# A change to a kernel

A Trainium2 kernel in Tile. Each change is traced through the code before it is run; then its result is given, and at the end why.

## The inputs

From the reference program:

~~~python
kernel_name = 'mk_conv_attn_hybrid_d2_conv_nchw128_c3f0bf'
~~~

The reference program's inputs, by name, type and shape:

~~~text
x: float32 [4, 128, 64, 64]
L0_conv_Wq: float32 [2, 4, 32, 128]
L0_conv_Wk: float32 [2, 4, 32, 128]
L0_conv_Wv: float32 [2, 4, 32, 128]
L0_conv_Wo: float32 [2, 4, 128, 32]
L0_conv_cpe_w: float32 [128, 1, 3, 3]
L0_conv_cpe_b: float32 [128]
L0_conv_ln_g: float32 [1, 128, 1, 1]
L0_conv_ln_b: float32 [1, 128, 1, 1]
L1_attn_W: float32 [384, 128]
L1_attn_b: float32 [384]
L1_ffn_W: float32 [128, 128]
L1_ffn_V: float32 [128, 128]
L1_ffn_gamma: float32 [128]
L1_ffn_beta: float32 [128]
~~~

## The kernel

This version passes the check below. Parts that the changes do not touch are left out, as marked.

~~~python
import math
from contextlib import ExitStack
import concourse.bass as bass
import concourse.tile as tile
from concourse import mybir
from concourse.masks import make_identity
from concourse._compat import with_exitstack
F32 = mybir.dt.float32
BF16 = mybir.dt.bfloat16
AF = mybir.ActivationFunctionType
ALU = mybir.AluOpType
AX = mybir.AxisListType
PSUM = bass.MemoryType.PSUM
ENGINES = [getattr(mybir.EngineType, e) for e in ("PE", "DVE", "Activation", "Pool", "SP")]
P = 128
B, H, W = 4, 64, 64
T = H * W
WS = 16
NB = H // WS
WT = WS * WS
BR, HEADS, HD = 2, 4, 32
KR = 2
BLOCKS = ((0, 6, 0), (6, 10, 4), (10, 16, 8))
BAND = WS * W
NCH = BAND // P
BIG = 1.0e30
LAM = 0.5
SEGS = 128
SEG = T // SEGS
NH = 2 * NB
HSEGS = SEGS // NH
WARM = 11
TOL = 5e-7
TINY, HUGE = 1e-30, 1e30
QROWS = 4
NQT = WS // QROWS
QT = QROWS * WS
QKEY0 = (0, 2, 6, 8)
@with_exitstack
def conv_attn_hybrid(ctx: ExitStack, tc: tile.TileContext, ins: dict, out: bass.AP):
    nc = tc.nc
    fast = ExitStack()
    const = fast.enter_context(tc.tile_pool(name="const", bufs=1))
    dram = fast.enter_context(tc.tile_pool(name="dram", bufs=1, space=bass.MemoryType.DRAM))
    dram4 = fast.enter_context(tc.tile_pool(name="dram4", bufs=4, space=bass.MemoryType.DRAM))
    resd = [dram.tile([P, 2 * NB, BAND // 2], F32, name=f"resd{b}") for b in range(B)]
    def loaded(name, shape, dt=F32, src=None, eng=None):
        t = const.tile(shape, dt, name=name)
        (eng or nc.sync).dma_start(t, ins[name] if src is None else src)
        return t
    ident = const.tile([P, P], F32, name="ident")
    make_identity(nc, ident)
    ones = const.tile([P, P], F32, name="ones")
    nc.vector.memset(ones, 1.0)
    zeros = const.tile([P, P], BF16, name="zeros")
    nc.vector.memset(zeros, 0.0)
    causal = const.tile([P, P], F32, name="causal")
    nc.vector.memset(causal, 1.0)
    nc.gpsimd.affine_select(
        out=causal,
        in_=causal,
        compare_op=ALU.is_ge,
        fill=0.0,
        base=0,
        pattern=[[1, P]],
        channel_multiplier=-1,
    )
    mhalf = const.tile([P, NCH], F32, name="mhalf")
    nc.vector.memset(mhalf, -0.5)
    main, layer0 = ExitStack(), ExitStack()
    p1, p2, p3, px, p6 = (
        main.enter_context(tc.tile_pool(name=name, bufs=bufs, side="right"))
        for name, bufs in (("p1", 1), ("p2", 2), ("p3", 3), ("px", 3), ("p6", 6))
    )
    a1 = layer0.enter_context(tc.tile_pool(name="a1", bufs=1))
    a2 = layer0.enter_context(tc.tile_pool(name="a2", bufs=2))
    ps = main.enter_context(tc.tile_pool(name="ps", bufs=8, space=PSUM))
# ... lines 78 to 80 left out
    def load_head(n):
        b, wi = bands[n]
        heads[n] = a1.tile([P, P], F32, tag="head", name="head")
        nc.sync.dma_start(heads[n], ins["xt"][b, wi, :, 0, :])
    def load(n, pieces=1):
        b, wi = bands[n]
        xin[n] = p3.tile([P, NCH, P], F32, tag="xin", name="xin")
        for k in range(pieces):
            js = slice(k * NCH // pieces, (k + 1) * NCH // pieces)
            nc.sync.dma_start(xin[n][:, js, :], ins["xt"][b, wi, :, js, :])
    load(0, 2)
    load_head(1)
# ... lines 93 to 105 left out
    ab = loaded("ab", [P, 3])
    abv = loaded("abv", [P, P], src=ins["abv"].partition_broadcast(P))
    fwT = loaded("fwT", [P, P])
    fvT = loaded("fvT", [P, P])
    gamma = loaded("gamma", [P, 1])
    beta = loaded("beta", [P, 1])
    ab1 = const.tile([P, 2], F32, name="ab1")
    def prepare():
        rect = math.sqrt(1.0 + LAM * LAM * (BR - 1))
        nc.vector.tensor_scalar(woT[:, 0], woT[:, 0], 1.0 / rect, None, ALU.mult)
        nc.vector.tensor_scalar(woT[:, 1], woT[:, 1], LAM / rect, None, ALU.mult)
        nc.vector.tensor_scalar(ab1, ab[:, :2], 1.0, None, ALU.add)
    dmax = const.tile([P, 16], F32, name="dmax")
    nc.vector.memset(dmax, 1.0)
    dmin = const.tile([P, 16], F32, name="dmin")
    nc.vector.memset(dmin, 1.0)
    v1s = []
    for i in range(2):
        t = const.tile([P, 4, P + 1], F32, name=f"v1_{i}")
        nc.vector.memset(t, 1.0)
        v1s.append(t)
    stats = const.tile([P, B * T // 512, 6], F32, name="stats")
    wx = const.tile([P, B, NH, SEG, HSEGS], F32, name="wx")
    def here():
        return len(nc.cur_bb.bb.instructions)
    first = here()
    def in_order(first):
        before = {}
        for ins in nc.cur_bb.bb.instructions[first:]:
            if ins.engine in ENGINES:
                if ins.engine in before:
                    tc.add_manual_dep(
# ... lines 138 to 145 left out
    def bank():
        return ps.tile([P, 512], F32, tag="bank", name="bank")
    def run(g):
        for _ in g:
            pass
    scale = HD ** -0.5
    def measured(pieces, eps, factors=False):
        n = len(pieces)
        st = p6.tile([P, 4, 6], F32, tag="st", name="st")
        mv = p6.tile([P, 4, 2], F32, tag="mv", name="mv")
        for j, piece in enumerate(pieces):
            nc.vector.bn_stats(st[:, j, :], piece)
        for j in range(n):
            nc.vector.bn_aggr(mv[:, j, :], st[:, j, :])
        if factors:
            both = p6.tile([P, 2, 4], F32, tag="both", name="both")
            rs = both[:, 0, :]
        else:
            rs = p6.tile([P, 4], F32, tag="rs", name="rs")
        nc.gpsimd.tensor_scalar(rs[:, :n], mv[:, :n, 1], eps, 1.0, ALU.add, ALU.mult)
        nc.gpsimd.tensor_tensor(rs[:, :n], rs[:, :n], mhalf[:, :n], ALU.pow)
        if factors:
            nc.gpsimd.tensor_tensor(both[:, 1, :n], mv[:, :n, 0], rs[:, :n], ALU.mult)
            return both
        return pieces, mv, rs
    def normed(found, tiles, tag):
        pieces, mv, rs = found
        xn = tiles.tile([P, 4, P], F32, tag=tag, name=tag)
        for j, piece in enumerate(pieces):
            nc.vector.tensor_scalar(
                xn[:, j, :], piece, mv[:, j, 0:1], rs[:, j : j + 1], ALU.subtract, ALU.mult
            )
        return xn
    def turned(xn, j0, n):
        tps = bank()
        for j in range(n):
            nc.tensor.transpose(tps[:, j * P : (j + 1) * P], xn[:, j0 + j, :], ident)
        return tps
    ypads = {}
    y2s = {}
    def padded(n):
        if n not in ypads:
            ypads[n] = a2.tile([P, WS + 2, W + 2], F32, tag="ypad", name="ypad")
        return ypads[n]
    def edges(n):
        y, wi = ypads[n], bands[n][1]
        below = wi < NB - 1
        ks = slice(1, WS + 1 + below)
        nc.gpsimd.tensor_copy(y[:, ks, 0:1], y[:, ks, 1:2])
        nc.gpsimd.tensor_copy(y[:, ks, W + 1 :], y[:, ks, W : W + 1])
        if wi == 0:
            nc.gpsimd.tensor_copy(y[:, 0, :], y[:, 1, :])
        if below:
            nc.gpsimd.tensor_copy(padded(n + 1)[:, 0, :], y[:, WS, :])
        else:
            nc.gpsimd.tensor_copy(y[:, WS + 1, :], y[:, WS, :])
    class Group:
        def __init__(self, n, j0, j1):
            self.n, self.j0, self.j1, self.k = n, j0, j1, j1 - j0
        def measure(self):
            b, wi = bands[self.n]
            pieces = [
                xin[self.n][:, j, :] if j < NCH else heads.pop(self.n + 1)
                for j in range(self.j0, self.j1)
            ]
            self.both = measured(pieces, 1e-6, True)
            self.small = self.k == 1
            if self.small:
                self.x = a1.tile([P, P], F32, tag="xfs", name="xfs")
            else:
                self.x = a2.tile([P, 4, P], F32, tag="xf", name="xf").rearrange("p j t -> p (j t)")
            nc.sync.dma_start(
                self.x[:, : self.k * P], ins["xc"][b, wi, :, self.j0 * P : self.j1 * P]
            )
        def send(self):
            self.there = dram4.tile([2, P, self.k], F32, tag=f"both_d{self.k}", name="both_d")
            nc.sync.dma_start(self.there.rearrange("f p j -> p f j"), self.both[:, :, : self.k])
        def spread(self):
            self.all = (a1 if self.small else a2).tile(
                [P, 2, P if self.small else 4 * P], F32, tag=f"all{self.small}", name="all"
            )
            nc.sync.dma_start(
                self.all[:, :, : self.k * P],
                self.there.rearrange("f p j -> f (p j)").partition_broadcast(P),
            )
        def scale(self):
            x = self.x[:, : self.k * P]
            nc.gpsimd.tensor_tensor(x, x, self.all[:, 0, : self.k * P], ALU.mult)
            nc.gpsimd.tensor_tensor(x, x, self.all[:, 1, : self.k * P], ALU.subtract)
        def evict(self):
            x = self.x[:, : self.k * P].rearrange("c (r w j) -> c j r w", r=2, w=W)
            def rows(dst, src):
                nc.scalar.activation(
                    dst[:, :, 1 : W + 1].rearrange("c (j r) w -> c j r w", r=src.shape[2]),
                    src,
                    AF.Identity,
                    bias=ln_b,
                    scale=ln_g,
                )
            y, k = padded(self.n), min(self.j1, NCH) - self.j0
            if k:
                rows(y[:, 2 * self.j0 + 1 : 2 * (self.j0 + k) + 1, :], x[:, :k])
# ... lines 248 to 250 left out
    def norm_rows(n):
        b, wi = bands[n]
        y = padded(n)
        below = wi < NB - 1
        first, end = (0 if wi == 0 else 1), NCH + below
        def evict(dst, src):
            nc.scalar.activation(dst, src, AF.Identity, bias=ln_b, scale=ln_g)
        groups = [(0, 4), (4, 8), (8, 9)] if wi == 0 else [(1, 5), (5, end)]
        found, xn = {}, {}
        def measure(g):
            if g < len(groups):
                pieces = [
                    xin[n][:, j, :] if j < NCH else heads.pop(n + 1) for j in range(*groups[g])
                ]
                found[g] = measured(pieces, 1e-6)
        def scale(g):
            if g < len(groups):
                xn[g] = normed(found.pop(g), a2, "xf")
        def turn(g):
            j0, j1 = groups[g]
            rows = turned(xn.pop(g), 0, j1 - j0)[:, : (j1 - j0) * P]
            rows = rows.rearrange("p (r w) -> p r w", w=W)
            k1 = min(2 * j1 + 1, WS + 2)
            evict(y[:, 2 * j0 + 1 : k1, 1 : W + 1], rows[:, : k1 - 2 * j0 - 1, :])
            if j1 > NCH:
                evict(padded(n + 1)[:, 1:3, 1 : W + 1], rows[:, 2 * (NCH - j0) :, :])
        measure(0)
        yield
        measure(1)
        yield
        scale(0)
        yield
        for g in range(len(groups)):
            turn(g)
            scale(g + 1)
            measure(g + 2)
            yield
        edges(n)
    def taps(y2, y, c0, width, each):
        for tap in range(9):
            dy, dx = divmod(tap, 3)
            src = y[:, dy : dy + WS, c0 + dx : c0 + dx + width]
            if tap == 0:
                nc.scalar.activation(y2, src, AF.Identity, bias=cpe_b, scale=cpe_w[:, 0:1])
            else:
                nc.vector.scalar_tensor_tensor(y2, src, cpe_w[:, tap : tap + 1], y2, ALU.mult, ALU.add)
            if tap % each == 0:
                yield
    diag = wx[:, B - 1].rearrange("p n s k -> p (n s k)")[:, : 9 * P]
    diag = diag.rearrange("p (t c) -> p t c", c=P)
    def multiply_first(wj):
        half, k = divmod(wj, 2)
        if k == 0:
            y2s[0, half] = a2.tile([P, 2, WT], F32, tag="y2w", name="y2w")
        y = ypads.pop(0) if wj == NB - 1 else ypads[0]
        cps = bank()[:, :WT]
        for tap in range(9):
            dy, dx = divmod(tap, 3)
            src = y[:, dy : dy + WS, wj * WS + dx : wj * WS + dx + WS]
            nc.tensor.matmul(cps, diag[:, tap, :], src, start=tap == 0, stop=tap == 8)
            if tap == 3:
                yield
        nc.scalar.activation(y2s[0, half][:, k, :], cps, AF.Identity, bias=cpe_b)
    def convolve_first(wj):
        half, k = divmod(wj, 2)
        if k == 0:
            y2s[0, half] = a2.tile([P, 2, WT], F32, tag="y2w", name="y2w")
        y2 = y2s[0, half][:, k, :].rearrange("p (r c) -> p r c", c=WS)
        run(taps(y2, ypads[0], wj * WS, WS, 8))
    def convolve(n, half):
        y = ypads[n] if half == 0 else ypads.pop(n)
        y2 = a1.tile([P, WS, 2 * WS], F32, tag="y2", name="y2")
        yield from taps(y2, y, half * 2 * WS, 2 * WS, 1)
        y2w = a2.tile([P, 2, WT], F32, tag="y2w", name="y2w")
        nc.scalar.copy(
            y2w.rearrange("p n (r c) -> p n r c", c=WS),
            y2.rearrange("p r (n c) -> p n r c", c=WS),
        )
        y2s[n, half] = y2w
    def window_inputs(w, n, wj):
        y2 = y2s[n, wj // 2][:, wj % 2, :]
        for name, wT in (("q", wqT), ("k", wkT)):
# ... lines 333 to 341 left out
            w[name] = a1.tile([P, BR * WT], F32, tag=name, name=name)
            nc.scalar.copy(w[name], pps)
            yield
        vps = bank()
        v_sb = a2.tile([P, 3, BR * P], F32, tag="v_sb", name="v_sb")
        for e in range(2):
# ... lines 348 to 353 left out
            )
        nc.scalar.copy(v_sb[:, 0::2, :], vps.rearrange("p (e t) -> p e t", e=2))
        nc.sync.dma_start(v_sb[:64, 1, :], v_sb[64:, 0, :])
        nc.sync.dma_start(v_sb[64:, 1, :], v_sb[:64, 2, :])
        w["v"] = v_sb
        yield
    pieces = [(br, n) for br in range(BR) for n in range(len(BLOCKS))]
    def spans(br, n):
        r0, r1, key0 = BLOCKS[n]
        return slice(br * WT + r0 * WS, br * WT + r1 * WS), br * WT + key0 * WS
    def logits(w):
# ... lines 365 to 368 left out
        for br, n in pieces:
            cols, k0 = spans(br, n)
            for h in range(HEADS):
                rows = slice(h * HD, (h + 1) * HD)
                nc.tensor.matmul(
                    sps[h][:, cols],
                    w["k"][rows, k0 : k0 + P],
                    w["q"][rows, cols],
                    start=False,
                    stop=(br, n) == pieces[-1],
                )
        for h in range(HEADS):
            es = a2.tile([P, BR * WT], F32, tag=f"es{h}", name=f"es{h}")
            nc.scalar.activation(es, sps[h], AF.Exp, scale=scale)
            w["es", h] = es
    def sums(w):
        dps = bank()
        for h in range(HEADS):
            rows = slice(h * HD, (h + 1) * HD)
            nc.tensor.matmul(dps[rows], ones[:, :HD], w["es", h], start=True, stop=True)
        den = a1.tile([P, BR * WT], F32, tag="den", name="den")
        nc.scalar.copy(den, dps)
        w["dc"] = a2.tile([P, 16], F32, tag="dc", name="dc")
        nc.sync.dma_start(w["dc"], den[::HD, :])
    def inverses(w):
        dc = w["dc"]
        nc.vector.tensor_tensor(dc, dc, pad_c, ALU.add)
        rc = a2.tile([P, 16], F32, tag="rc", name="rc")
        nc.vector.reciprocal(rc, dc)
        nc.vector.tensor_tensor(dmax, dmax, dc, ALU.max)
        nc.vector.tensor_tensor(dmin, dmin, dc, ALU.min)
        rd = dram4.tile([HEADS, BR * WT], F32, tag="rd", name="rd")
        nc.sync.dma_start(rd.rearrange("h (a e) -> (h a) e", e=16), rc)
        w["rd"] = rd
    def to_rows(w):
        w["rden"] = a1.tile([P, BR * WT], F32, tag="rden", name="rden")
        nc.sync.dma_start(w["rden"], w["rd"].unsqueeze(1).to_broadcast([HEADS, HD, BR * WT]))
    def weighted(w):
        ops = bank()
# ... lines 408 to 419 left out
        w["o"] = a1.tile([P, BR * WT], F32, tag="o_sb", name="o_sb")
        nc.scalar.copy(w["o"], ops)
    oTs = {}
    def scaled(n, wj, w):
        if wj == 0:
            oTs[n] = p1.tile([P, BR, WS, W], F32, tag="oT", name="oT")
        nc.gpsimd.tensor_tensor(
            oTs[n][:, :, :, wj * WS : (wj + 1) * WS],
            w["o"].rearrange("p (a r c) -> p a r c", a=BR, c=WS),
            w["rden"].rearrange("p (a r c) -> p a r c", a=BR, c=WS),
            ALU.mult,
        )
    states = {}
    class Half:
        def __init__(self, n, s):
            self.n, self.s = n, s
            self.b, self.hb = bands[n][0], 2 * bands[n][1] + s
    def output0(h):
        oT = oTs[h.n].rearrange("p a r c -> p a (r c)")
        h.x = px.tile([P, 4, P], F32, tag="x1", name="x1")
# ... lines 440 to 452 left out
            yps.rearrange("p (j c) -> p j c", c=P),
            xin[h.n][:, 4 * h.s : 4 * h.s + 4, :],
            ALU.add,
        )
        if h.s == 1:
            del oTs[h.n], xin[h.n]
    def measure(h):
        h.found = measured([h.x[:, j, :] for j in range(4)], 1e-5)
    def norm(h):
        h.xn = normed(h.found, p3, "xn")
    def turn(h):
        h.xl = p2.tile([P, 512], F32, tag="xl", name="xl")
        nc.scalar.copy(h.xl, turned(h.xn, 0, 4))
    def feature(h, m):
        zps = bank()
        nc.tensor.matmul(zps, awT[:, m * P : (m + 1) * P], h.xl, start=True, stop=True)
        low = p2.tile([P, 512], F32, tag="low", name="low")
        nc.scalar.activation(low, zps, AF.Exp, bias=ab[:, m : m + 1])
        f = p2.tile([P, 512], F32, tag=f"f{m}", name=f"f{m}")
        nc.vector.tensor_scalar(low, low, 1.0, None, ALU.min)
        nc.vector.scalar_tensor_tensor(f, zps, ab1[:, m : m + 1], low, ALU.add, ALU.max)
        return f
    def queries(h):
        h.qT = feature(h, 0)
    def keys(h):
        h.kT = feature(h, 1)
    def values(h):
        vvps = bank()
        for j in range(4):
            nc.tensor.matmul(
                vvps[:, j * P : (j + 1) * P],
                h.xl[:, j * P : (j + 1) * P],
                awT[:, 2 * P :],
                start=True,
# ... lines 487 to 495 left out
    def turn_keys(h):
        tps = bank()
        for j in range(4):
            nc.tensor.transpose(tps[:, j * P : (j + 1) * P], h.kT[:, j * P : (j + 1) * P], ident)
        h.k1 = p2.tile([P, 512], F32, tag="k1", name="k1")
        nc.scalar.copy(h.k1, tps)
    def scores(h):
        aps = bank()
        for j in range(4):
            c = slice(j * P, (j + 1) * P)
            nc.tensor.matmul(aps[:, c], h.kT[:, c], h.qT[:, c], start=True, stop=True)
        h.aT = p2.tile([P, 4, P], F32, tag="aT", name="aT")
        nc.vector.tensor_tensor(
            h.aT,
            aps.rearrange("p (j d) -> p j d", d=P),
            causal.unsqueeze(1).to_broadcast([P, 4, P]),
            ALU.mult,
        )
    def accumulate(h):
        h.states = [states.get(h.b)]
        count = 4 - (h.hb == NH - 1)
        for e in range(2):
            dps = bank()
            ds = [dps[:, i * (P + 1) : (i + 1) * (P + 1)] for i in range(min(2, count - 2 * e))]
            for i, d in enumerate(ds):
                j = 2 * e + i
                nc.tensor.matmul(
                    d, h.k1[:, j * P : (j + 1) * P], h.v1[:, j, :], start=True, stop=True
                )
            for d in ds:
                new = p6.tile([P, P + 1], F32, tag="state", name="state")
                if h.states[-1] is None:
                    nc.vector.tensor_copy(new, d)
                else:
                    nc.vector.tensor_tensor(new, h.states[-1], d, ALU.add)
                h.states.append(new)
        states[h.b] = h.states[-1]
    def attend(h, e):
# ... lines 534 to 544 left out
                    start=False,
                    stop=True,
                )
        rd = p3.tile([P, 2, 1], F32, tag="rd", name="rd")
        nc.vector.tensor_scalar(rd, nv[:, :, P:], 1e-6, None, ALU.add)
        nc.vector.reciprocal(rd, rd)
        for i in range(2):
            x = h.x[:, 2 * e + i, :]
            nc.vector.scalar_tensor_tensor(x, nv[:, i, :P], rd[:, i, :], x, ALU.mult, ALU.add)
    def keep(h):
        rs = p1.tile([P, SEG, HSEGS], F32, tag="rs_o", name="rs_o")
        nc.scalar.copy(rs, turned(h.x, 0, 4).rearrange("p (k s) -> p s k", s=SEG))
        nc.sync.dma_start(resd[h.b][:, h.hb], rs.rearrange("p s k -> p (s k)"))
    def turn_last(h):
        h.xl = p2.tile([P, 512], F32, tag="xl2", name="xl2")
        nc.scalar.copy(h.xl, turned(h.xn, 0, 4))
    def product(h):
        wps = bank()
        nc.tensor.matmul(wps, fwT, h.xl, start=True, stop=True)
        nc.scalar.copy(wx[:, h.b, h.hb], wps.rearrange("p (k s) -> p s k", s=SEG))
        nc.vector.bn_stats(
            stats[:, h.b * NH + h.hb, :], wx[:, h.b, h.hb].rearrange("p s k -> p (s k)")
        )
    def layer1(n, last):
        a, c = Half(n, 0), Half(n, 1)
        y, z = last
        order = [
            (keep, z), None,
            (norm, z), (product, y), None,
            (output0, a), (measure, a), None,
            (turn_last, z), None,
            (norm, a), (output0, c), (measure, c), None,
            (turn, a), None,
            (product, z), (norm, c), None,
            (queries, a), None,
            (keys, a), None,
            (turn, c), None,
            (values, a), None,
            (queries, c), None,
            (scores, a), None,
            (keys, c), None,
            (turn_keys, a), None,
            (values, c), None,
            (accumulate, a), None,
            (turn_keys, c), None,
            (attend, a, 0), None,
            (attend, a, 1), (measure, a), None,
            (scores, c), (keep, a), None,
            (accumulate, c), (norm, a), None,
            (attend, c, 0), None,
            (turn_last, a), (attend, c, 1), (measure, c), None,
        ]
        for what in order:
            if what is None:
                yield
            elif what[1] is not None:
                what[0](*what[1:])
        halves[n] = a, c
    halves = {}
    def layer1_end(y, z):
        norm(z)
        product(y)
        yield
        keep(z)
        turn_last(z)
        yield
        product(z)
    places = [(n, wj) for n in range(len(bands)) for wj in range(NB)]
    def front():
        steps = [[] for _ in range(24 + 21 * len(bands))]
        def at(k, do, *args):
            steps[max(k, 0)].append((do, *args))
        for n in range(1, len(bands)):
            k0, k1 = (0 if n == 1 else 24 + 21 * (n - 2)), 24 + 21 * (n - 2)
            wi = bands[n][1]
            cuts = [(0, 4), (4, 8), (8, 9)] if wi == 0 else [(1, 5), (5, NCH + (wi < NB - 1))]
            for e, (j0, j1) in enumerate(cuts):
                g = Group(n, j0, j1)
                at(k0 - 1 + e, g.measure)
                at(k0 + 1 + e, g.send)
                at(k0 + 3 + e, g.spread)
                at(k0 + 6 + min(e, 1), g.scale)
                at(k0 + 8 + min(e, 1), g.evict)
            at(k0 + 9, edges, n)
            for half, ks in enumerate(
                (
                    (10, 10, 11, 12, 13, 14, 15, 15, 16, 16),
                    (17, 17, 18, 19, 19, 22, 23, 24, 25, 25),
                )
            ):
                for e, k in enumerate(ks):
                    at((k0 if half == 0 else k1) + k, tap_of, n, half, e)
        for step in steps:
            for do, *args in step:
                do(*args)
            yield
    convolved = {}
    def tap_of(n, half, e):
        if e == 0:
            convolved[n, half] = convolve(n, half)
        next(convolved[n, half], None)
    nc.vector.tensor_scalar(cpe_w[:, 4:5], cpe_w[:, 4:5], 1.0, None, ALU.add)
    for tap in range(9):
        nc.scalar.activation(diag[:, tap, :], ident, AF.Copy, scale=cpe_w[:, tap : tap + 1])
    run(norm_rows(0))
    load_head(2)
# ... lines 651 to 659 left out
    def between(i, gap):
        next(behind, None)
        if i < len(places) and (i == 0 or i % NB or gap in (0, 2, 4)):
            next(ahead, None)
    for i in range(len(places) + 2):
        inside, after = i < len(places), 1 <= i <= len(places)
        if inside:
            n, wj = places[i]
            logits(windows[i])
        if 2 <= i:
            m, wjm = places[i - 2]
            if wjm == NB - 1:
                run(behind)
                behind = layer1(m, halves.pop(m - 1, (None, None)))
        between(i, 0)
        if after:
            to_rows(windows[i - 1])
        if inside and wj == 2:
            if n + 3 < len(bands) and bands[n + 2][1] < NB - 1:
                load_head(n + 3)
            if n + 2 < len(bands):
                load(n + 2)
        between(i, 1)
        if after:
# ... lines 684 to 699 left out
        if i == len(places):
            layer0.close()
            early = fast.enter_context(tc.tile_pool(name="early", bufs=1))
            res = early.tile([P, B - 1, NH, SEG, HSEGS], F32, name="res")
            for b in range(B - 1):
                nc.sync.dma_start(res[:, b].rearrange("p n s k -> p n (s k)"), resd[b])
        run(inputs)
        if inside:
# ... lines 708 to 713 left out
    sp = fast.enter_context(tc.tile_pool(name="sp", bufs=1))
    rec = ExitStack()
    ring = rec.enter_context(tc.tile_pool(name="ring", bufs=3))
    ZBUFS = 3
    ps_r = rec.enter_context(tc.tile_pool(name="ps_r", bufs=ZBUFS, space=PSUM))
    ps_m = rec.enter_context(tc.tile_pool(name="ps_m2", bufs=1, space=PSUM))
    late = sp.tile([P, NH, SEG, HSEGS], F32, name="late")
    for n0 in (0, NH // 2):
        ns = slice(n0, n0 + NH // 2)
        nc.sync.dma_start(late[:, ns].rearrange("p n s k -> p n (s k)"), resd[B - 1][:, ns])
    mv = sp.tile([P, 2], F32, name="mv")
    nc.vector.bn_aggr(mv, stats.rearrange("p n s -> p (n s)"))
    sc = sp.tile([P, 1], F32, name="sc")
# ... lines 727 to 729 left out
    shift = sp.tile([P, 1], F32, name="shift")
    nc.vector.tensor_tensor(shift, mv[:, 0:1], sc, ALU.mult)
    nc.vector.tensor_tensor(shift, beta, shift, ALU.subtract)
    rounds = [(s, False) for s in range(SEG - WARM + 1, SEG)] + [(s, True) for s in range(SEG)]
    COLS = B * SEGS
    GC = COLS // 2
    seeds = {}
    def seed(k, g):
        if 2 * k < len(rounds):
            s = rounds[2 * k][0]
            seeds[k, g] = ps_r.tile([P, 2, GC], F32, tag=f"z{g}", name=f"z{g}")
            nc.vector.tensor_scalar(
                seeds[k, g].rearrange("p r (m k) -> p r m k", k=HSEGS),
                wx[:, 2 * g : 2 * g + 2, :, s : s + 2, :].rearrange("p b n s k -> p s (b n) k"),
                sc,
                shift,
                ALU.mult,
                ALU.add,
            )
    idle = sp.tile([P, 1], F32, name="idle")
    nc.scalar.activation(idle, ones[:, :1], AF.Sigmoid)
    for _ in range(ZBUFS):
        for g in range(2):
            bk = ps_r.tile([P, COLS], F32, tag=f"z{g}", name=f"z{g}")
# ... lines 754 to 756 left out
    warm = sp.tile([P, B, SEGS + 1], F32, name="warm")
    nc.gpsimd.memset(warm[:, :, 0:1], 0.0)
    halves = [(0, GC), (GC, COLS)]
    last = ring.tile([P, COLS], F32, tag="ys", name="ys", bufs=6)
    for c0, c1 in halves:
        nc.scalar.activation(
            last[:, c0:c1].rearrange("p (m k) -> p m k", k=HSEGS),
            wx[:, c0 // SEGS : c1 // SEGS, :, SEG - WARM, :].rearrange("p b n k -> p (b n) k"),
            AF.Sigmoid,
            bias=shift,
            scale=sc,
        )
    first = here()
# ... lines 770 to 772 left out
    for r, (s, counts) in enumerate(rounds):
        seed(r // 2 + ZBUFS - 1, r % 2)
        moved, were_moved = rounds[r] == (SEG - 1, False), rounds[r] == (0, True)
        ys = None if moved else ring.tile([P, COLS], F32, tag="ys", name="ys", bufs=6)
        for g, (c0, c1) in enumerate(halves):
            b = slice(c0 // SEGS, c1 // SEGS)
            z = seeds[r // 2, g][:, r % 2, :]
            nc.tensor.matmul(
                z,
                fvT,
                warm[:, b, :SEGS] if were_moved else last[:, c0:c1],
                start=False,
                stop=True,
                skip_group_check=True,
            )
            if moved:
                nc.scalar.activation(
                    warm[:, b, 1:], z.rearrange("p (b k) -> p b k", k=SEGS), AF.Sigmoid
                )
            else:
                nc.scalar.activation(ys[:, c0:c1], z, AF.Sigmoid)
        if not moved:
            last = ys
        if counts:
            ot = ring.tile([P, COLS], F32, tag="ot", name="ot", bufs=8)
            x = res[:, :, :, s, :].rearrange("p b n k -> p (b n) k"), late[:, :, s, :]
            for eng, x, m0, m1 in ((nc.gpsimd, x[0], 0, 24), (nc.vector, x[1], 24, 32)):
                eng.tensor_tensor(
                    ot.rearrange("p (m k) -> p m k", k=HSEGS)[:, m0:m1],
                    x,
                    ys.rearrange("p (m k) -> p m k", k=HSEGS)[:, m0:m1],
                    ALU.add,
                )
            nc.sync.dma_start(out[s].rearrange("p b k -> p (b k)"), ot)
    NG = 4
    okc = sp.tile([P, NG + 1], F32, name="okc")
    d = sp.tile([P, COLS], F32, name="d")
    for i, (b0, b1) in enumerate(((0, 2), (2, B))):
        end = last[:, b0 * SEGS : b1 * SEGS].rearrange("p (b k) -> p b k", k=SEGS)
        for k, (side, op) in enumerate(((ALU.add, ALU.is_ge), (ALU.subtract, ALU.is_le))):
            nc.vector.scalar_tensor_tensor(
                d[:, b0 * SEGS : b1 * SEGS].rearrange("p (b k) -> p b k", k=SEGS),
# ... lines 815 to 825 left out
    okp = ps_m.tile([P, 512], F32, tag="bank", name="bank")
    nc.tensor.matmul(okp[:1, : NG + 1], ones[:, :1], okc, start=True, stop=True)
    oks = sp.tile([1, 1], F32, name="oks")
    nc.vector.tensor_reduce(oks, okp[:1, : NG + 1], AX.X, ALU.add)
    bad = sp.tile([1, 1], mybir.dt.int32, name="bad")
# ... lines 831 to 838 left out
def general(ctx: ExitStack, tc: tile.TileContext, ins: dict, out: bass.AP):
    nc = tc.nc
    const = ctx.enter_context(tc.tile_pool(name="gconst", bufs=1))
    ident = const.tile([P, P], F32, name="ident")
    make_identity(nc, ident)
    ident16 = const.tile([P, P], BF16, name="ident16")
    nc.vector.tensor_copy(ident16, ident)
    ones = const.tile([P, P], F32, name="ones")
    nc.vector.memset(ones, 1.0)
    mean_col = const.tile([P, 1], F32, name="mean_col")
    nc.vector.memset(mean_col, 1.0 / P)
    center = const.tile([P, P], F32, name="center")
    nc.vector.tensor_scalar(center, ident, -1.0 / P, None, ALU.add)
    causal = const.tile([P, P], F32, name="causal")
    nc.vector.memset(causal, 1.0)
# ... lines 854 to 862 left out
    eps6 = const.tile([P, 1], F32, name="eps6")
    nc.vector.memset(eps6, 1e-6)
    eps5 = const.tile([P, 1], F32, name="eps5")
    nc.vector.memset(eps5, 1e-5)
    def loaded(name, shape, dt=F32, src=None, eng=None):
        t = const.tile(shape, dt, name=name)
        (eng or nc.sync).dma_start(t, ins[name] if src is None else src)
        return t
    wqT = loaded("wqT", [P, BR * P])
    wkT = loaded("wkT", [P, BR * P])
    wvT = loaded("wvT", [P, BR * P])
    ln_b = loaded("ln_b", [P, 1])
    ln_g = loaded("ln_g", [P, P], src=ins["ln_g"].rearrange("p o -> (p o)").partition_broadcast(P))
    cpe_w = loaded("cpe_w", [P, 9])
    cpe_b = loaded("cpe_b", [P, 1])
    band = const.tile([P, NQT, 4, P], BF16, name="band")
# ... lines 879 to 884 left out
    ab = loaded("ab", [P, 3], eng=nc.scalar)
    abv = loaded("abv", [P, P], src=ins["abv"].partition_broadcast(P), eng=nc.scalar)
    fwT = loaded("fwT", [P, P], eng=nc.scalar)
    fvT = loaded("fvT", [P, P], eng=nc.scalar)
    gamma = loaded("gamma", [P, 1], eng=nc.scalar)
# ... lines 890 to 895 left out
    for i in range(2):
        t = const.tile([P, BR, NQT, HEADS, QT], F32, name=f"qbd{i}")
        nc.gpsimd.memset(t, 0.0)
        qbd.append(t)
    res = const.tile([P, B, T], F32, name="res")
    rs3 = const.tile([P, B, T // P], F32, name="rs3")
    stats = const.tile([P, B * T // 512, 6], F32, name="stats")
    awTc = const.tile([P, 3 * P], F32, name="awTc")
    fwTc = const.tile([P, P], F32, name="fwTc")
    fwc = const.tile([P, P], F32, name="fwc")
    main = ExitStack()
    p2 = main.enter_context(tc.tile_pool(name="g_p2", bufs=2))
    p3 = main.enter_context(tc.tile_pool(name="g_p3", bufs=3))
    ps_s = main.enter_context(tc.tile_pool(name="g_ps_s", bufs=2, space=PSUM))
    ps_t = main.enter_context(tc.tile_pool(name="g_ps_t", bufs=2, space=PSUM))
    ps_m = main.enter_context(tc.tile_pool(name="g_ps_m", bufs=4, space=PSUM))
    def bank(pool=ps_m, tag="bank"):
        return pool.tile([P, 512], F32, tag=tag, name=tag)
    wps = bank()
    nc.tensor.matmul(wps[:, : 3 * P], center, awT, start=True, stop=True)
    nc.vector.tensor_copy(awTc, wps[:, : 3 * P])
    wps = bank()
    nc.tensor.matmul(wps[:, :P], center, fwT, start=True, stop=True)
    nc.tensor.matmul(wps[:, P : 2 * P], fwT, center, start=True, stop=True)
    nc.vector.tensor_copy(fwTc, wps[:, :P])
    nc.vector.tensor_copy(fwc, wps[:, P : 2 * P])
    def spread(rstd, n, rows, pool):
        diag = pool.tile([P, 512], F32, tag="diag", name="diag")
        for j in range(n):
            nc.gpsimd.tensor_scalar(
                diag[:, j * P : (j + 1) * P], ident, rstd[j], 1.0, ALU.mult, ALU.mult
            )
        bc = bank()
        nc.tensor.matmul(bc[:, : n * P], rows, diag[:, : n * P], start=True, stop=True)
        return bc
    def rstd_of(vps, rstd, n, eps):
        std = p2.tile([P, 16], F32, tag="std", name="std")
        nc.scalar.activation(std[:, :n], vps[:, :n], AF.Sqrt, bias=eps)
        nc.vector.reciprocal(rstd, std[:, :n])
    def variance(vps, at, src, n, keep=None):
        cps = bank()
        nc.tensor.matmul(cps[:, : n * P], center, src, start=True, stop=True)
        if keep is not None:
            nc.vector.tensor_copy(keep, cps[:, : n * P])
        sq = p2.tile([P, 512], F32, tag="sq", name="sq")
        nc.scalar.activation(sq[:, : n * P], cps[:, : n * P], AF.Square)
        for j in range(n):
            nc.tensor.matmul(
# ... lines 944 to 949 left out
    def norm_band(b, wi):
        x_t = p2.tile([P, WS + 2, W], F32, tag="x_t", name="x_t")
# ... lines 952 to 959 left out
        ypad = p2.tile([P, WS + 2, W + 2], F32, tag="ypad", name="ypad")
        vps = bank()
        xc = p2.tile([P, 3, 384], F32, tag="xc", name="xc")
        for g in range(3):
            variance(vps, 3 * g, xf[:, g * 384 : (g + 1) * 384], 3, keep=xc[:, g, :])
        rstd = p2.tile([P, 16], F32, tag="rstd", name="rstd")
# ... lines 966 to 980 left out
    scale = HD ** -0.5
    def window_inputs(wj, ypad, qb):
        y2 = p2.tile([P, WT], F32, tag="y2", name="y2")
# ... lines 984 to 1010 left out
        k_sb = p2.tile([P, BR, WT], F32, tag="k_sb", name="k_sb")
        nc.scalar.copy(k_sb.rearrange("p a t -> p (a t)"), kps)
        v_sb = p2.tile([P, NQT, BR * P], F32, tag="v_sb", name="v_sb")
        for half in range(2):
# ... lines 1015 to 1021 left out
        den = p2.tile([P, NQT, 4], F32, tag="den", name="den")
        nm = p2.tile([P, NQT, 4], F32, tag="nm", name="nm")
        return dict(qb=qb, k_sb=k_sb, v_sb=v_sb, den=den, nm=nm, attnT=[])
    def attend(w, a):
        k0 = QKEY0[a] * WS
# ... lines 1027 to 1040 left out
        mx = p3.tile([P, 4], F32, tag="mx", name="mx")
# ... lines 1042 to 1045 left out
        es = p3.tile([P, 4, P], F32, tag="es", name="es")
# ... lines 1047 to 1056 left out
    def turn(w, es):
        tps = bank(ps_t, "tps")
        for i in range(4):
            nc.tensor.transpose(tps[:, i * P : (i + 1) * P], es[:, i, :], ident)
        at = p3.tile([P, 4, P], F32, tag="at", name="at", bufs=5)
        nc.vector.tensor_copy(at.rearrange("p i q -> p (i q)"), tps)
        w["attnT"].append(at)
    def window_output(b, wi, wj, x_t, w):
        den, nm, v_sb, attnT = w["den"], w["nm"], w["v_sb"], w["attnT"]
        e0 = p2.tile([P, NQT, 4], F32, tag="e0", name="e0")
# ... lines 1067 to 1072 left out
        for half in range(2):
# ... lines 1074 to 1086 left out
            o_sb = p2.tile([P, 8, HD], F32, tag="o_sb", name="o_sb")
# ... lines 1088 to 1103 left out
        oT = p2.tile([P, 2, NQT, QT], F32, tag="oT", name="oT")
# ... lines 1105 to 1122 left out
    def linear_attention(b, wi):
# ... lines 1124 to 1128 left out
        rstd = p2.tile([P, 16], F32, tag="rstd", name="rstd")
        rstd_of(vps, rstd[:, :8], 8, eps5)
        yield
        for s in range(2):
# ... lines 1133 to 1135 left out
            xl = p2.tile([P, 512], F32, tag="xl", name="xl")
            nc.vector.tensor_tensor(xl, tok, bc, ALU.mult)
            qk = []
            for m in range(2):
                zps = bank()
                nc.tensor.matmul(zps, awTc[:, m * P : (m + 1) * P], xl, start=True, stop=True)
                low = p2.tile([P, 512], F32, tag="low", name="low")
                nc.vector.tensor_scalar(low, zps, ab[:, m : m + 1], 0.0, ALU.add, ALU.min)
                f = p2.tile([P, 512], F32, tag=f"f{m}", name=f"f{m}")
# ... lines 1145 to 1150 left out
            v1 = p2.tile([P, 4, P + 1], F32, tag="v1", name="v1")
# ... lines 1152 to 1171 left out
            k1 = p2.tile([P, 512], F32, tag="k1", name="k1")
# ... lines 1173 to 1177 left out
            aT = p2.tile([P, 4, P], F32, tag="aT", name="aT")
# ... lines 1179 to 1186 left out
            for j in range(4):
# ... lines 1188 to 1196 left out
                new = p2.tile([P, P + 1], F32, tag="state", name="state")
# ... lines 1198 to 1202 left out
                rd = p3.tile([P, 1], F32, tag="rd", name="rd")
                nc.vector.tensor_scalar(rd, nps[:, P : P + 1], 1e-6, None, ALU.add)
                nc.vector.reciprocal(rd, rd)
                yt = p2.tile([P, P], F32, tag="yt", name="yt")
# ... lines 1207 to 1217 left out
        for s in range(2):
# ... lines 1219 to 1221 left out
            xl = p2.tile([P, 512], F32, tag="xl", name="xl")
# ... lines 1223 to 1229 left out
    normed = {0: norm_band(*bands[0])}
# ... lines 1231 to 1260 left out
    sp = ctx.enter_context(tc.tile_pool(name="g_sp", bufs=2))
    ps_r = ctx.enter_context(tc.tile_pool(name="g_ps_r", bufs=2, space=PSUM))
    ps_m = ctx.enter_context(tc.tile_pool(name="ps_m2", bufs=2, space=PSUM))
    mv = sp.tile([P, 2], F32, name="mv")
    nc.vector.bn_aggr(mv, stats.rearrange("p n s -> p (n s)"))
    sc = sp.tile([P, 1], F32, name="sc")
# ... lines 1267 to 1269 left out
    shift = const.tile([P, 1], F32, name="shift")
# ... lines 1271 to 1273 left out
    wps = ps_m.tile([P, 512], F32, tag="bank", name="bank")
    nc.tensor.transpose(wps[:, :P], fwc, ident)
    fws = const.tile([P, P], F32, name="fws")
    nc.vector.tensor_copy(fws, wps[:, :P])
    NB = T // P
    def inputs_of(tb):
        diag = sp.tile([P, 512], F32, tag="diag", name="diag")
# ... lines 1281 to 1289 left out
        bc = ps_m.tile([P, 512], F32, tag="bank", name="bank")
        nc.tensor.matmul(bc, ones, diag, start=True, stop=True)
        xl = sp.tile([P, P, B], F32, tag="xl", name="xl")
# ... lines 1293 to 1299 left out
        rps = ps_r.tile([P, P, B], F32, tag="rps", name="rps")
# ... lines 1301 to 1311 left out
    for tb in range(NB):
# ... lines 1313 to 1315 left out
        ys = sp.tile([P, P, B], F32, tag="ys", name="ys", bufs=3)
# ... lines 1317 to 1323 left out
        ot = sp.tile([P, B, SEG, P // SEG], F32, tag="ot", name="ot")
# ... lines 1325 to 1350 left out
def _masks():
# ... lines 1352 to 1368 left out
    return keys.reshape(P, P), queries.reshape(P, BR * WT), np.tile(pad.reshape(HD, 16), (HEADS, 1))
def kernel(**inputs):
# ... lines 1371 to 1374 left out
    def get(name):
        return np.asarray(inputs[name])
# ... lines 1377 to 1419 left out
    for name, a in arrays.items():
        a = np.ascontiguousarray(a)
        sent[f"in_{name}"] = a
        ins[name] = nc.dram_tensor(
            f"in_{name}", a.shape, mybir.dt.from_np(a.dtype), kind="ExternalInput"
        ).ap()
    out = nc.dram_tensor("out_0", (SEG, P, B, SEGS), F32, kind="ExternalOutput").ap()
# ... lines 1427 to 1431 left out
~~~

## The check

Each version is built for the chip and then run in the instruction-level simulator with its race detector on. The run must end, and the outputs must be finite and agree with the reference within bounds. A version can fail by a data race, a semaphore race, a deadlock, NaN or inf, wrong values, a read of memory that it has not written, or a refusal by the build. The simulator fills memory that was never written with NaN and refuses most reads of bytes that still belong to an earlier tile. Tile gives a tile its slot at its first write; tiles of one tag take their slots in the order in which the code first writes them, while other ready work may be reordered; a deadlock over slots is found when the kernel is built.

## Change 1, to the kernel above

~~~diff
--- before.py
+++ after.py
@@ -65,6 +65,8 @@
         pattern=[[1, P]],
         channel_multiplier=-1,
     )
+    center = const.tile([P, P], F32, name="center")
+    nc.vector.tensor_scalar(center, ident, -1.0 / P, None, ALU.add)
     mhalf = const.tile([P, NCH], F32, name="mhalf")
     nc.vector.memset(mhalf, -0.5)
     main, layer0 = ExitStack(), ExitStack()
@@ -115,6 +117,10 @@
         nc.vector.tensor_scalar(woT[:, 0], woT[:, 0], 1.0 / rect, None, ALU.mult)
         nc.vector.tensor_scalar(woT[:, 1], woT[:, 1], LAM / rect, None, ALU.mult)
         nc.vector.tensor_scalar(ab1, ab[:, :2], 1.0, None, ALU.add)
+    def centre(w):
+        cps = bank()[:, : w.shape[1]]
+        nc.tensor.matmul(cps, center, w, start=True, stop=True)
+        nc.vector.tensor_copy(w, cps)
     dmax = const.tile([P, 16], F32, name="dmax")
     nc.vector.memset(dmax, 1.0)
     dmin = const.tile([P, 16], F32, name="dmin")
@@ -459,7 +465,7 @@
     def measure(h):
         h.found = measured([h.x[:, j, :] for j in range(4)], 1e-5)
     def norm(h):
-        h.xn = normed(h.found, p3, "xn")
+        h.xn = normed(h.found, p2, "xn")
     def turn(h):
         h.xl = p2.tile([P, 512], F32, tag="xl", name="xl")
         nc.scalar.copy(h.xl, turned(h.xn, 0, 4))
@@ -551,17 +557,26 @@
         for i in range(2):
             x = h.x[:, 2 * e + i, :]
             nc.vector.scalar_tensor_tensor(x, nv[:, i, :P], rd[:, i, :], x, ALU.mult, ALU.add)
+    def send(h):
+        h.there = dram4.tile([P, 4], F32, tag="rs_d", name="rs_d")
+        nc.sync.dma_start(h.there, h.found[2])
+    def spread(h):
+        h.rs = p2.tile([P, 512], F32, tag="rs_b", name="rs_b")
+        nc.sync.dma_start(h.rs, h.there.rearrange("p j -> (p j)").partition_broadcast(P))
     def keep(h):
-        rs = p1.tile([P, SEG, HSEGS], F32, tag="rs_o", name="rs_o")
-        nc.scalar.copy(rs, turned(h.x, 0, 4).rearrange("p (k s) -> p s k", s=SEG))
-        nc.sync.dma_start(resd[h.b][:, h.hb], rs.rearrange("p s k -> p (s k)"))
-    def turn_last(h):
-        h.xl = p2.tile([P, 512], F32, tag="xl2", name="xl2")
-        nc.scalar.copy(h.xl, turned(h.xn, 0, 4))
+        h.xs = p2.tile([P, SEG, HSEGS], F32, tag="rs_o", name="rs_o")
+        nc.scalar.copy(h.xs, turned(h.x, 0, 4).rearrange("p (k s) -> p s k", s=SEG))
+        nc.sync.dma_start(resd[h.b][:, h.hb], h.xs.rearrange("p s k -> p (s k)"))
     def product(h):
         wps = bank()
-        nc.tensor.matmul(wps, fwT, h.xl, start=True, stop=True)
-        nc.scalar.copy(wx[:, h.b, h.hb], wps.rearrange("p (k s) -> p s k", s=SEG))
+        nc.tensor.matmul(wps, fwT, h.xs.rearrange("p s k -> p (s k)"), start=True, stop=True)
+        n = P // SEG
+        nc.vector.tensor_tensor(
+            wx[:, h.b, h.hb].rearrange("p s (j n) -> p s j n", n=n),
+            wps.rearrange("p (s j n) -> p s j n", n=n, j=4),
+            h.rs.rearrange("p (n s j) -> p s j n", n=n, j=4),
+            ALU.mult,
+        )
         nc.vector.bn_stats(
             stats[:, h.b * NH + h.hb, :], wx[:, h.b, h.hb].rearrange("p s k -> p (s k)")
         )
@@ -569,17 +584,17 @@
         a, c = Half(n, 0), Half(n, 1)
         y, z = last
         order = [
-            (keep, z), None,
-            (norm, z), (product, y), None,
-            (output0, a), (measure, a), None,
-            (turn_last, z), None,
-            (norm, a), (output0, c), (measure, c), None,
+            (keep, z), (spread, y), None,
+            None,
+            (output0, a), (measure, a), (send, z), None,
+            (product, y), None,
+            (norm, a), (output0, c), (measure, c), (spread, z), None,
             (turn, a), None,
-            (product, z), (norm, c), None,
+            (norm, c), None,
             (queries, a), None,
             (keys, a), None,
             (turn, c), None,
-            (values, a), None,
+            (product, z), (values, a), None,
             (queries, c), None,
             (scores, a), None,
             (keys, c), None,
@@ -590,9 +605,9 @@
             (attend, a, 0), None,
             (attend, a, 1), (measure, a), None,
             (scores, c), (keep, a), None,
-            (accumulate, c), (norm, a), None,
-            (attend, c, 0), None,
-            (turn_last, a), (attend, c, 1), (measure, c), None,
+            (accumulate, c), None,
+            (attend, c, 0), (send, a), None,
+            (attend, c, 1), (measure, c), None,
         ]
         for what in order:
             if what is None:
@@ -602,38 +617,35 @@
         halves[n] = a, c
     halves = {}
     def layer1_end(y, z):
-        norm(z)
+        keep(z)
+        spread(y)
+        yield
+        send(z)
         product(y)
-        yield
-        keep(z)
-        turn_last(z)
+        spread(z)
         yield
         product(z)
     places = [(n, wj) for n in range(len(bands)) for wj in range(NB)]
     def front():
         steps = [[] for _ in range(24 + 21 * len(bands))]
         def at(k, do, *args):
-            steps[max(k, 0)].append((do, *args))
+            steps[k].append((do, *args))
         for n in range(1, len(bands)):
-            k0, k1 = (0 if n == 1 else 24 + 21 * (n - 2)), 24 + 21 * (n - 2)
+            k0, k1 = (6 if n == 1 else 24 + 21 * (n - 2)), 24 + 21 * (n - 2)
             wi = bands[n][1]
             cuts = [(0, 4), (4, 8), (8, 9)] if wi == 0 else [(1, 5), (5, NCH + (wi < NB - 1))]
             for e, (j0, j1) in enumerate(cuts):
                 g = Group(n, j0, j1)
-                at(k0 - 1 + e, g.measure)
-                at(k0 + 1 + e, g.send)
-                at(k0 + 3 + e, g.spread)
-                at(k0 + 6 + min(e, 1), g.scale)
-                at(k0 + 8 + min(e, 1), g.evict)
-            at(k0 + 9, edges, n)
-            for half, ks in enumerate(
-                (
-                    (10, 10, 11, 12, 13, 14, 15, 15, 16, 16),
-                    (17, 17, 18, 19, 19, 22, 23, 24, 25, 25),
-                )
-            ):
-                for e, k in enumerate(ks):
-                    at((k0 if half == 0 else k1) + k, tap_of, n, half, e)
+                at(k0 - 6 + e, g.measure)
+                at(k0 - 4 + e, g.send)
+                at(k0 - 2 + e, g.spread)
+                at(k0 + 1 + min(e, 1), g.scale)
+                at(k0 + 3 + min(e, 1), g.evict)
+            at(k0 + 4, edges, n)
+            left, right = range(5, 15), (15, 15, 16, 17, 18, 19, 20, 22, 24, 24)
+            for half, k, ks in ((0, k0, left), (1, k1, right)):
+                for e, off in enumerate(ks):
+                    at(k + off, tap_of, n, half, e)
         for step in steps:
             for do, *args in step:
                 do(*args)
@@ -671,6 +683,8 @@
             if wjm == NB - 1:
                 run(behind)
                 behind = layer1(m, halves.pop(m - 1, (None, None)))
+        if i == 2:
+            centre(fwT)
         between(i, 0)
         if after:
             to_rows(windows[i - 1])
~~~

### Trace

1. The hunks, in order.
 - `center`: new const tile [128,128] F32, ident minus 1/128.
 - `centre(w)`: one PSUM `bank`, one matmul, one copy back into `w`.
 - `norm`: tag `xn` moves from p3 to p2.
 - New `send`/`spread`: DRAM tag `rs_d`, SBUF p2 tag `rs_b`. `keep` holds `h.xs` (tag `rs_o`, p1 to p2). `turn_last` and tag `xl2` go. `product` multiplies `h.xs` and scales by `h.rs`.
 - `order` in `layer1` and the body of `layer1_end` are rearranged.
 - `front`: new step offsets, `k0` of band 1 becomes 6, and `max(k, 0)` goes.
 - `centre(fwT)` at `i == 2`.

2. `center` and `centre`. `ident` is complete before the add. The matrix is symmetric, so the matmul gives fwT minus its mean over partitions (the input channels); later `fwT.T @ x` therefore acts on centred x. The output is [128,128] F32, 512 bytes of one bank; VectorE reads PSUM and writes SBUF, both legal. The first `product` must follow `i == 2`. `layer1(0)` is created at i = 5 with `last` equal to (None, None), and its None entries are skipped. The first product comes from `layer1(1)`, later still.

3. Does the column order in `product` agree? SEG is 32, HSEGS 16, n = 128/32 = 4. Token t = 128j + p = 32k + s gives k = 4j + n and p = 32n + s. `h.xs` column is 16s + 4j + n, which `"p (s j n)"` names. The DRAM row is 4p + j = 4(32n + s) + j, which `"p (n s j)"` names. The destination `(j n)` is k. All are [128,32,4,4], with one PSUM input. The values agree.

4. Lifetimes of the new tiles. `rs_o`: keep(a), keep(c), product(a), product(c), then the next keep(a), so two slots suffice. `rs_b`: spread(y) and product(y) come before spread(z), so two suffice. `found[2]` (tag `rs`, six slots) is passed by one later `measure` before `send`. `xn`: turn(a) comes before norm(c). In `layer1_end`, send(z) precedes spread(z), and product(z) follows. These orders fit.

5. Space. xn −2 KiB, `rs_o` +2, `xl2` −4, `rs_b` +4: net zero per partition, plus 512 bytes for `center`. The total cannot be formed from the printed lines.

6. Does `layer1` still free `xin` in time? It has 24 yields before and after, and `output0(c)` is in segment five both times. The load of band n+2 at i = 4n+2 comes after seven trips of `behind`. That is unchanged.

7. `front` for a middle band, n = 3: k0 = k1 = 45. Measures are at 39 and 40, in the last window of band 1, after `load(3)` at `wj == 2` there. Evicts are at 48 and 49, edges at 49. Half 0 taps are at 50 to 59, half 1 at 60 to 69. Does `ypad` of band 4, first written no earlier than step 49, meet readers of band 2 still to come? Band 2 has k1 = 24, so its last tap is at step 48, before 49. Two slots hold. The last band, n = 15, has k1 = 297 and ends at 321, below 360 steps. No index is negative: n = 1 starts at 6 − 6 = 0.

8. `front` for n = 1. `k0` is 6, but `k1` is `24 + 21 * (n - 2)` = 3. Half 0 uses `range(5, 15)` from 6: steps 11, 12, ..., 20. Half 1 uses `(15, 15, 16, 17, 18, 19, 20, 22, 24, 24)` from 3: steps 18, 18, 19, 20, 21, 22, 23, 25, 27, 27. The two halves overlap on steps 18 to 20. In the earlier version half 0 ended at 16 and half 1 began at 20.

9. Which buffer do the halves share? `y2 = a1.tile([P, WS, 2 * WS], F32, tag="y2", name="y2")`, and `a1` has `bufs=1`: one slot. `taps` with `each` = 1 yields once per tap, so e = 0 does tap 0, e = 8 does tap 8, and e = 9 runs `nc.scalar.copy` from `y2`. By code order:
 - step 18: half 0 tap 7 (VectorE); then half 1 tap 0 (`nc.scalar.activation` into a new `y2`) and tap 1 (VectorE);
 - step 19: half 0 tap 8 (VectorE); half 1 tap 2;
 - step 20: half 0 copy (ScalarE), the last reader of the first `y2`.

10. Does this only cost time? The second `y2` gets its slot at its first write, half 1 tap 0, and the slot is released only when every accessor of the first `y2` is done, including tap 8 and the copy. If the scheduler could put the copy before that activation, the work would resolve. But `in_order` walks the instructions from `first` and, for each engine in `ENGINES`, calls `tc.add_manual_dep(` against the previous instruction of that engine. That keeps ScalarE in code order: the activation of step 18 before the copy of step 20. The activation needs the slot that the copy frees, and the copy is chained behind the activation. VectorE closes a second ring: half 1 tap 1 at step 18 waits on tap 0, while half 0 tap 8 at step 19 is chained behind tap 1 and must finish before the slot is released.

11. Part of `in_order` and its call after the window loop are in left-out lines. The printed `first = here()` before this section and the walk over `nc.cur_bb` show its purpose; a second `first = here()` precedes the recurrence. `ypads.pop(1)` at step 18 does no harm, since half 0 captured `y` at step 11.

12. Weighing. The new arithmetic, the DRAM round trip and the other bands' schedules hold. The slot cycle on `y2` for band 1 does not depend on data or timing: with the per-engine order enforced, no schedule breaks it, and a slot deadlock is found during the build, before any value is computed. The only way out would be that the unseen lines leave this section unchained. The forecast is a deadlock over the single `y2` slot.

Verdict before the run: it deadlocks (chance of passing: 7 in 100).

### Result

The version deadlocked.

~~~text
DeadlockException: Deadlock detected!
Tile y2_689 (needed by I-690, InstActivation from kernel.py::300) is waiting for a slot of tag 'y2' (without tag= or offset=, a tile's tag is its name) of pool 'a1' (bufs=1); all of that tag's slots are held by y2_530.
If the tiles on a line above must be live at the same time, raise bufs= for their tag or give some of them another tag.
  line 1441, in kernel: with tile.TileContext(nc) as tc:
~~~

## Trying a fix

Step 10 found this ring: y2_689 is half 1's tile, I-690 its tap 0 activation, and y2_530 half 0's tile in the one-slot tag. Half 0 must copy before step 18; delaying half 1 instead would postpone the inputs of band 1's later windows.

~~~diff
--- before.py
+++ after.py
@@ -643,5 +643,6 @@
                 at(k0 + 3 + min(e, 1), g.evict)
             at(k0 + 4, edges, n)
-            left, right = range(5, 15), (15, 15, 16, 17, 18, 19, 20, 22, 24, 24)
+            left = (5, 5, 6, 7, 8, 9, 10, 10, 11, 11) if n == 1 else range(5, 15)
+            right = (15, 15, 16, 17, 18, 19, 20, 22, 24, 24)
             for half, k, ks in ((0, k0, left), (1, k1, right)):
                 for e, off in enumerate(ks):
~~~

Band 1's half 0 now occupies steps 11 to 17, after its edges at 10, and its copy precedes half 1's first write at 18. Half 1 ends at 27, before band 2's half 0 at 29 and band 3's first ypad write at 28. Other bands already keep their halves apart. No tile or byte is added. The remaining risk is a fault in the new arithmetic, the round trip or left-out lines that the deadlock hid. Chance of passing: 87 in 100.

The patched version passed the check.

The run confirms that separating band 1's halves cures the fault; the patched version was not run on a chip. "Half 0 must copy before step 18" is too strict: half 0's entries are appended first within a step, so a copy on step 18 would also do. The patch gives up one tap per step for band 1's half 0. The later bands have `k0` equal to `k1` and need no mending.

## Why change 1 failed

The rule is that with `bufs=1` no use of one tile may be chained behind the first write of the next tile of its tag. It comes from the slot release that step 10 states. Before the change, the offsets themselves protected band 1: half 0's copy came on step 16 and half 1's first write on step 20, although the two halves counted from different bases.

On a chip. The build stops while the instructions are being ordered, so no program exists and nothing reaches a chip.

The trace in hindsight. The forecast was right. Steps 8 to 10 decided it and hold when recounted.

Part of `in_order` and its call are in left-out lines, so the chaining used in step 10 and discussed in step 11 is not printed in full. The result agrees with it without showing those lines.

The patched version keeps the new `product`, `centre` and DRAM round trip and passes. For this check that bears out steps 2 to 4 and shows that the space, whose total step 5 could not form, is enough.

To carry over. When a hand-made step schedule gives two generators different bases, compute the absolute steps of the special first case and check that no use of a `bufs=1` tile waits, through an engine's enforced order or through data, for the first write of the next tile of that tag. Where each engine keeps code order, emitting all those uses before that write is enough.
